# A change to a kernel

A Trainium2 kernel in raw Bass for eight cores. Each change is traced through the code before it is run; then its result is given, and at the end why.

## The inputs

The reference program's inputs, by name, type and shape, before any split over the cores:

~~~text
x: float32 [64, 128, 128]
adj: float32 [128, 128]
L0_gnn_Wg0: float32 [128, 128]
L0_gnn_bg0: float32 [128]
L0_gnn_Wg1: float32 [128, 128]
L0_gnn_bg1: float32 [128]
L0_gnn_Wih: float32 [4, 512, 128]
L0_gnn_Whh: float32 [4, 512, 128]
L0_gnn_bih: float32 [4, 512]
L0_gnn_bhh: float32 [4, 512]
L1_gnn_W1: float32 [128, 128]
L1_gnn_b1: float32 [128]
L1_gnn_W2: float32 [128, 128]
L1_gnn_b2: float32 [128]
L2_gnn_W: float32 [3, 128, 128]
L2_gnn_bias: float32 [128]
L3_gnn_Wqkv: float32 [128, 384]
L3_gnn_Wo: float32 [128, 128]
~~~

## The kernel

This version passes the check below. Parts that the changes do not touch are left out, as marked.

~~~python
from contextlib import ExitStack
import concourse.bass as bass
from concourse import mybir
F32 = mybir.dt.float32
ALU = mybir.AluOpType
ACT = mybir.ActivationFunctionType
AX = mybir.AxisListType
CORES = 8
N = 128
GB = 4
LANES = 2
GW = GB * N
SKIPS = 4
PTS = 8
H = N // 2
SEG = 8
REFINE = 2
SWEEPS = 2
LN_EPS = 1e-5
NEG = -1e30
TINY = 1e-30
SPLIT = 1e-10
ZERO = 1e-8
LEAST = 1e-17
NONE = 1e-31
RESCALE = 4
E2_MIN = 1e-14
CLUSTER = 0.25
GUARD = 1e-24
CLIP = 1e15
REC_MAX = 1e7
CUT = N // 8
EPS_LAPACK = 2.0 ** -24
NSTEP = N - 2
WIDTH = 4.0
FIRST_STEP = WIDTH / (N * PTS)
def build(nc, x, adj, Wg0, bg0, Wg1, bg1, Wih, Whh, bih, bhh, W1, b1, W2, b2, W3, b3, Wqkv, Wo, out):
    B = x.shape[0]
    assert B == LANES * GB
    T = B * N
    with ExitStack() as ctx:
        sbuf = lambda name, shape: ctx.enter_context(nc.sbuf_tensor(name, shape, F32))
        sem = lambda name: ctx.enter_context(nc.semaphore(name))
        bank = [ctx.enter_context(nc.psum_tensor(f"bank{i}", [128, 512], F32)) for i in range(8)]
        ident, ones, below, beside = (sbuf(n, [N, N]) for n in ("ident", "ones", "below", "beside"))
# ... lines 46 to 52 left out
        lap, deg_row, hs = sbuf("lap", [N, N]), sbuf("deg_row", [N, N]), sbuf("hs", [N, 8])
        BQ = sbuf("BQ", [N, 2, N])
        xrow = [sbuf(f"xrow{i}", [N, N]) for i in range(2)]
        inv_gam, gam_rep = sbuf("inv_gam", [N, N]), sbuf("gam_rep", [N, N])
        prod, upd = sbuf("prod", [N, 3]), sbuf("upd", [N, 2])
        terms_B = sbuf("terms_B", [N, N])
        hc = sbuf("hc", [N, 16])
        least_col, half_col = sbuf("least_col", [N, 1]), sbuf("half_col", [N, 1])
        junk_v, junk_a = sbuf("junk_v", [N, N]), sbuf("junk_a", [N, N])
        tail, sumsq, norm, sgn = (sbuf(n, [N, 1]) for n in ("tail", "sumsq", "norm", "sgn"))
        D_rep, E_rep, NE2 = sbuf("D_rep", [N, N]), sbuf("E_rep", [N, N]), sbuf("NE2", [N, N])
        QT = sbuf("QT", [N, N])
        shifts = sbuf("shifts", [N, PTS])
# ... lines 66 to 72 left out
        PAIRS = SEG // 2
# ... lines 74 to 79 left out
        QFB = sbuf("QFB", [N, 2, N])
        RFB = sbuf("RFB", [N, 2, N])
        gam, onehot, dxs = sbuf("gam", [N, N]), sbuf("onehot", [N, N]), sbuf("dxs", [N, N])
        zdn, zup, zt = sbuf("zdn", [N, N]), sbuf("zup", [N, N]), sbuf("zt", [N, N])
        AU, E, rec = sbuf("AU", [N, N]), sbuf("E", [N, N]), sbuf("rec", [N, N])
        es, sg = sbuf("es", [N, 64]), sbuf("sg", [N, 64])
        VT, U, UT = sbuf("VT", [N, N]), sbuf("U", [N, N]), sbuf("UT", [N, N])
# ... lines 87 to 94 left out
        NPG = 4 * SKIPS
# ... lines 96 to 109 left out
        G = matrices[:, 0:H // 2 * 8 * PTS].rearrange("p (j r c d f) -> p j r c d f", r=2, c=2, d=2, f=PTS)
# ... lines 111 to 121 left out
        e_vec, e_ten, e_pool = sem("e_vec"), sem("e_ten"), sem("e_pool")
        rows_done, rows_read = sem("rows_done"), sem("rows_read")
        wt_done, wt_read = sem("wt_done"), sem("wt_read")
        setup_done, setup_read = sem("setup_done"), sem("setup_read")
        (x_ready, w_ready, sgn_done, sumsq_done, norm_done, y_done, hh_own) = (sem(n) for n in
            ("x_ready", "w_ready", "sgn_done", "sumsq_done", "norm_done", "y_done", "hh_own"))
        factor_B_ready, terms_B_done, B_updated = (sem(n) for n in ("factor_B_ready", "terms_B_done", "B_updated"))
        gamma_set = sem("gamma_set")
        q_final, qt_done, qt_read = sem("q_final"), sem("qt_done"), sem("qt_read")
        NA = ("agg", "lin", "lin1", "mix")
        pA, rA = {n: sem("pA_" + n) for n in NA}, {n: sem("rA_" + n) for n in NA}
# ... lines 133 to 142 left out
        NB = ("back", "agg", "lin", "lout", "spec", "split0", "split1", "split2", "mixs", "xT", "qk", "val", "score",
# ... lines 144 to 147 left out
        LN = [{n: sem(f"ln{i}_{n}") for n in ("in", "stat", "aggr", "ve", "rstd", "shift", "out")} for i in range(4)]
        first_out, out_stored = sem("first_out"), sem("out_stored")
        FUNC = {0: ACT.Sigmoid, 1: ACT.Sigmoid, 2: ACT.Tanh, 3: ACT.Sigmoid}
        ORDER = {3: (0, 2, 3), 4: (0, 2, 1, 3)}
        lanes = range(LANES)
        FIRST, SECOND = range(GB // 2), range(GB // 2, GB)
# ... lines 154 to 159 left out
        FILL_FROM, PIECES = 4, {"agg": GB, "lin": 2 * GB, "lin1": 2 * GB, "mix": GB}
# ... lines 161 to 165 left out
        WEIGHTS_FROM, PER_WEIGHT = at + 4, 3
        SETUPS = 3
# ... lines 168 to 175 left out
        CMP_BEFORE = 1
        def windows(p, L, s):
            v4 = hid[:, :].rearrange("p (b t) -> p b t", t=N)[:, L * GB:(L + 1) * GB, 0:N // p * p]
            return v4.rearrange("p b (w q) -> p b w q", q=p)[:, :, :, s]
# ... lines 180 to 183 left out
        def _(sp):
# ... lines 185 to 197 left out
            sp.dma_start(b1_col[:, :], b1.unsqueeze(1)).then_inc(ld_w, 16)
            sp.dma_start(b2_rep[:, :], b2.unsqueeze(0).broadcast_to([N, N])).then_inc(ld_w, 16)
            sp.dma_start(b3_rep[:, :], b3.unsqueeze(0).broadcast_to([N, N])).then_inc(ld_w, 16)
            for L in lanes:
                for done, graphs in ((first_out, FIRST), (LN[3]["out"], SECOND))[::1 if L == 0 else -1]:
# ... lines 203 to 207 left out
        def _(act):
            act.wait_ge(rows_done, 1)
            act.activation(rows_row[:, :], bank[6][0:1, 0:N], ACT.Copy).then_inc(rows_read, 1)
            def take_up(name, L):
                k, func = {"agg": (0, ACT.Copy), "lin": (1, ACT.Relu), "lin1": (0, ACT.Copy), "mix": (1, ACT.Relu)}[name]
                src = bank_conv(L, k)[:, :]
                dst = {"agg": aggA[L][:, :], "lin": linA[L], "lin1": lin1A[L], "mix": hid[:, L * GW:(L + 1) * GW]}[name]
                act.wait_ge(pA[name], L + 1)
                act.activation(dst, by_graph(src) if name.startswith("lin") else src, func).then_inc(rA[name], 1)
            def take_weight(i):
                if i < 8:
                    act.wait_ge(wt_done, i + 1)
                    dst = (WihT if i < 4 else WhhT)[:, 4 * (i % 4):4 * (i % 4) + 4, :]
                    act.activation(dst, by_graph(bank_conv(i % 4 // 2, i % 2)[:, :]), ACT.Copy).then_inc(wt_read, 1)
                    return
                act.wait_ge(setup_done, i - 7)
                if i == 8:
                    act.activation(WqkvT[:, :, :], by_graph(bank_conv(0, 0)[:, 0:3 * N]), ACT.Copy).then_inc(setup_read, 1)
                elif i == 9:
                    act.activation(b_col[:, :], bank_conv(0, 1)[:, 0:NPG], ACT.Copy).then_inc(setup_read, 1)
                else:
                    act.activation(Wqk[:, :], bank_conv(1, 1)[:, 0:N], ACT.Copy).then_inc(setup_read, 1)
                    act.activation(Wvo[:, :], bank_conv(1, 1)[:, N:2 * N], ACT.Copy).then_inc(setup_read, 1)
            for k in range(NSTEP):
                q = k + 1
                act.wait_ge(x_ready, k + 1)
                act.activation(junk_a[:, q:N], xrow[k % 2][:, q:N], ACT.Square, accum_out=sumsq[:, :]).then_inc(sumsq_done, 1)
                if k > 0 and k % RESCALE == 0:
                    act.wait_ge(gamma_set, k // RESCALE)
                act.activation(sgn[:, :], inv_gam[:, k:k + 1], ACT.Sign, scale=ZERO, bias=xrow[k % 2][:, q:q + 1])\
                    .then_inc(sgn_done, 1)
                if k in evacuate_at:
                    take_up(*evacuate_at[k])
                if k in weight_at:
                    take_weight(weight_at[k])
                act.wait_ge(factor_B_ready, k + 1)
                if k > 0:
                    act.wait_ge(B_updated, k)
                act.activation(terms_B[:, q:N], xrow[k % 2][:, q:N], ACT.Copy, scale=upd[:, 0:1]).then_inc(terms_B_done, 1)
            act.wait_ge(qt_done, 1)
            act.activation(QT[:, :], bank[7][:, N:2 * N], ACT.Copy).then_inc(qt_read, 1)
            act.wait_ge(levels_set, 1)
            act.activation(G[:, PAIRS:H // 2, 0, 0, :, :], spread_n(slice(PAIRS, H // 2)), ACT.Copy).then_inc(levels_spread, 1)
            def tanh(q, p, w, L):
                act.wait_ge(c_done, LANES * q + L + 1)
                act.activation(tanhc[L][:, 0:w], cell[L][:, 0:w], ACT.Tanh).then_inc(tanh_done, 1)
            for q, (p, s, nw, ng, n0) in enumerate(stages):
                w = GB * nw
                for L in lanes:
                    if q > 0:
                        act.wait_ge(h_done, LANES * (q - 1) + L + 1)
                    for k, gate in enumerate(ORDER[ng]):
                        act.wait_ge(gate_done, n0 + L * ng + k + 1)
                        act.activation(gates[L][:, k, 0:w], bank[4 * L + k][:, 0:w], FUNC[gate],
                                       bias=b_col[:, 4 * (p - 1) + gate:4 * (p - 1) + gate + 1]).then_inc(gate_read, 1)
                    if L > 0:
                        tanh(q, p, w, L - 1)
                tanh(q, p, w, LANES - 1)
            for L in lanes:
                act.wait_ge(h_done, LANES * (len(stages) - 1) + L + 1)
                act.activation(HS[L], by_graph(hid[:, L * GW:(L + 1) * GW]), ACT.Copy).then_inc(hid_copied, 1)
            def evac(src_bank, name, dst, k, L, func=ACT.Copy, **kw):
                act.wait_ge(pB[name], L + 1)
                act.activation(dst[L], by_graph(src_bank(L, k)[:, :]), func, **kw).then_inc(rB[name], 1)
            def exponentials(L):
                for b in range(GB):
                    if b in (FIRST[0], SECOND[0]):
                        act.wait_ge(sm_max, 2 * L + b // len(FIRST) + 1)
                    ins = act.activation(SC[L][:, b, :], SC[L][:, b, :], ACT.Exp, bias=smax[L][:, b:b + 1],
                                         accum_out=ssum[L][:, b:b + 1])
                ins.then_inc(sm_exp, 1)
# ... lines 279 to 304 left out
        def _(pool):
# ... lines 306 to 316 left out
                               pattern=[[-1, N]], channel_multiplier=1).then_inc(const_ready, 1)
            pool.affine_select(out=below[:, :], in_=below[:, :], compare_op=ALU.is_gt, fill=0.0, base=0,
                               pattern=[[-1, N]], channel_multiplier=1).then_inc(const_ready, 1)
            pool.affine_select(out=beside[:, :], in_=beside[:, :], compare_op=ALU.not_equal, fill=SPLIT, base=-1,
                               pattern=[[-1, N]], channel_multiplier=1).then_inc(consts_set, 1)
            pool.wait_ge(consts_set, 10)
            pool.affine_select(out=beside[:, :], in_=beside[:, :], compare_op=ALU.not_equal, fill=SPLIT, base=1,
                               pattern=[[-1, N]], channel_multiplier=1).then_inc(const_ready, 1)
            for t, fill in ((half_ident, 0.5), (off_diag, 0.0)):
                pool.affine_select(out=t[:, :], in_=t[:, :], compare_op=ALU.not_equal, fill=fill, base=0,
# ... lines 327 to 332 left out
            pool.wait_ge(e_pool, 3)
            pool.tensor_tensor(adj3T[:, 2 * N:3 * N], adjT[:, :], adj3T[:, 0:N], ALU.subtract).then_inc(e_pool, 1)
            pool.wait_ge(e_pool, 4)
            pool.tensor_tensor(adj3T[:, 2 * N:3 * N], adj3T[:, 2 * N:3 * N], adj3T[:, N:2 * N], ALU.subtract)\
                .then_inc(e_pool, 1)
            pool.affine_select(out=mask[:, :], in_=adj_sb[:, :], compare_op=ALU.is_ge, fill=NEG, base=0,
                               pattern=[[-1, N]], channel_multiplier=1).then_inc(e_pool, 1)
            for k in range(NSTEP):
                q = k + 1
                pool.wait_ge(sumsq_done, k + 1)
                pool.tensor_tensor(norm[:, :], sumsq[:, :], half_col[:, :], ALU.pow).then_inc(norm_done, 1)
                pool.wait_ge(terms_B_done, k + 1)
                pool.tensor_tensor(BQ[:, 0, q:N], BQ[:, 0, q:N], terms_B[:, q:N], ALU.add).then_inc(B_updated, 1)
            muls = 0
            def hidden(q, p, s, nw, ng, L):
                pool.wait_ge(tanh_done, LANES * q + L + 1)
                o, tc = gates[L][:, ng - 1, 0:GB * nw], tanhc[L][:, 0:GB * nw]
                if s < p - 1:
                    dst = hprev[L][:, 0:GB * nw]
                else:
                    dst = windows(p, L, s)
                    o, tc = (a.rearrange("p (b w) -> p b w", w=nw) for a in (o, tc))
                pool.tensor_tensor(dst, o, tc, ALU.mult).then_inc(h_done, 1)
            for q, (p, s, nw, ng, n0) in enumerate(stages):
                for L in lanes:
                    c = cell[L][:, 0:GB * nw]
                    gi, gg, gf = (gates[L][:, k, 0:GB * nw] for k in range(3))
                    pool.wait_ge(gate_read, n0 + L * ng + (2 if s == 0 else 3))
                    if s == 0:
                        pool.tensor_tensor(c, gi, gg, ALU.mult).then_inc(c_done, 1)
# ... lines 363 to 371 left out
            def root(i, L):
                pool.wait_ge(LN[i]["ve"], L + 1)
                pool.tensor_tensor(rstd[i][L][:, :], ve[i][L][:, :], nhalf[:, 0:GB], ALU.pow).then_inc(LN[i]["rstd"], 1)
# ... lines 375 to 393 left out
        def _(pe):
# ... lines 395 to 444 left out
            def weights(i):
                if i == 0:
                    pe.wait_ge(rA["mix"], LANES)
                    pe.wait_ge(ld_lstm, 64)
                    pe.wait_ge(ld_w, 16 * 8)
                if i < 8:
                    if i >= 4:
                        pe.wait_ge(wt_read, i - 3)
                    for m in range(4):
                        mm = pe.transpose(bank_conv(i % 4 // 2, i % 2)[:, m * N:(m + 1) * N], wnat[:, 4 * i + m, :],
                                          ident[:, :])
                    mm.then_inc(wt_done, 1)
                elif i == 8:
                    pe.wait_ge(wt_read, 5)
                    for m in range(3):
                        mm = pe.transpose(bank_conv(0, 0)[:, m * N:(m + 1) * N], Wqkv_sb[:, m, :], ident[:, :])
                    mm.then_inc(setup_done, 1)
                elif i == 9:
                    pe.wait_ge(wt_read, 6)
                    pe.matmul(bank_conv(0, 1)[:, 0:NPG], b_nat[:, 0, :], ident[0:NPG, 0:NPG], start=True, stop=False)
                    pe.matmul(bank_conv(0, 1)[:, 0:NPG], b_nat[:, 1, :], ident[0:NPG, 0:NPG], start=False, stop=True)\
                        .then_inc(setup_done, 1)
                else:
                    pe.wait_ge(wt_read, 8)
                    pe.wait_ge(setup_read, 1)
                    pe.matmul(bank_conv(1, 1)[:, 0:N], WqkvT[:, 0, :], WqkvT[:, 1, :], start=True, stop=True)
                    pe.matmul(bank_conv(1, 1)[:, N:2 * N], WqkvT[:, 2, :], Wo_sb[:, :], start=True, stop=True)\
                        .then_inc(setup_done, 1)
            conv = convolutions()
            for k in range(NSTEP):
                q = k + 1
                z = 2 if k % RESCALE == RESCALE - 1 else 1
                if k > 0:
                    pe.wait_ge(B_updated, k)
                pe.wait_ge(w_ready, k + 1)
                pe.matmul(bank_y[k % 2][:, q:N], prod[:, z:z + 1].broadcast_to([N, N]), BQ[:, 0, q:N], start=True, stop=True)\
                    .then_inc(y_done, 1)
                if k >= FILL_FROM:
                    next(conv, None)
                if k + 1 in weight_at:
                    weights(weight_at[k + 1])
            pe.wait_ge(B_updated, NSTEP)
            pe.wait_ge(q_final, 1)
            pe.matmul(bank[2][:, 0:1], BQ[:, 0, N - 1:N].broadcast_to([N, N]), BQ[:, 1, N - 1:N], start=True, stop=True)
            pe.transpose(bank[7][:, N:2 * N], BQ[:, 1, :], ident[:, :]).then_inc(qt_done, 1)
            pe.wait_ge(qt_read, 2)
            pe.wait_ge(setup_read, 4)
# ... lines 492 to 523 left out
            def keep_clock(times):
                for _ in range(times):
                    pe.matmul(bank[1][:, 0:N], ident[:, :], ident[:, :], start=True, stop=True)
            pe.wait_ge(vec_ready, 1)
            pe.transpose(bank[3][:, 0:N], zt[:, :], ident[:, :]).then_inc(e_ten, 1)
            pe.wait_ge(lam_in, 1)
            pe.matmul(bank[7][:, 0:N], ones[:, :], deg_row[:, :], start=True, stop=True).then_inc(lam_out, 1)
# ... lines 531 to 533 left out
            for r in range(REFINE):
                pe.wait_ge(rf_in, 3 * r + 1)
                pe.matmul(bank[4][:, 0:N], lap[:, :], U[:, :], start=True, stop=True).then_inc(rf_AU, 1)
                pe.matmul(bank[3][:, 0:N], U[:, :], U[:, :], start=True, stop=True).then_inc(rf_S, 1)
                pe.wait_ge(rf_in, 3 * r + 2)
                pe.matmul(bank[5][:, 0:N], U[:, :], AU[:, :], start=True, stop=True).then_inc(rf_C, 1)
                pe.wait_ge(rf_in, 3 * r + 3)
                pe.matmul(bank[4][:, 0:N], UT[:, :], E[:, :], start=True, stop=True).then_inc(rf_UE, 1)
# ... lines 542 to 549 left out
            def each(banks, name, k, L, lhsT, rhs, waits):
                for s in waits:
                    pe.wait_ge(s, L + 1)
                for b in range(GB):
                    o = banks(L, k)[:, b * N:(b + 1) * N]
                    if rhs is None:
                        mm = pe.transpose(o, lhsT[L][:, b, :], ident[:, :])
                    else:
                        mm = pe.matmul(o, lhsT[L][:, b, :], rhs(b), start=True, stop=True)
                mm.then_inc(pB[name], 1)
            def whole(banks, name, k, L, lhsT, src, waits):
                for s in waits:
                    pe.wait_ge(s, L + 1)
                pe.matmul(banks(L, k)[:, :], lhsT, flat(src[L]), start=True, stop=True).then_inc(pB[name], 1)
            adj_k = lambda k: (lambda b: adj3T[:, k * N:(k + 1) * N])
            def split(k, L):
                banks, place = ((bank2, 0), (bank2, 1), (bank1, 1))[k]
                each(banks, f"split{k}", place, L, X3, adj_k(k), [LN[1]["out"]])
            def mix_split(L):
                for k in range(3):
                    pe.wait_ge(rB[f"split{k}"], L + 1)
                for b in range(GB):
                    for k, Y in enumerate((Y0, Y1, Y2)):
                        mm = pe.matmul(bank2(L, 1)[:, b * N:(b + 1) * N], Y[L][:, b, :], W3_sb[:, k, :],
                                       start=k == 0, stop=k == 2)
                mm.then_inc(pB["mixs"], 1)
# ... lines 576 to 591 left out
            def query_key(L):
                whole(bank2, "qk", 1, L, Wqk[:, :], XT, [rB["xT"]])
            def value(L):
                each(bank2, "val", 0, L, XT, lambda b: Wvo[:, :], [])
            def score(L):
                each(bank2, "score", 1, L, XM, lambda b: XT[L][:, b, :], [rB["qk"]])
            def attend_T(L):
                each(bank2, "attT", 0, L, SC, None, [sm_exp, rB["val"]])
            def attend(L):
                each(bank2, "att", 1, L, Y0, lambda b: VV[L][:, b, :], [rB["attT"]])
# ... lines 602 to 616 left out
        def _(v):
            n = [0]
            def step(ins):
                n[0] += 1
                ins.then_inc(e_vec, 1)
                v.wait_ge(e_vec, n[0])
# ... lines 623 to 636 left out
            step(v.tensor_scalar(lap[:, :], lap[:, :], hs[:, 6:7], None, ALU.mult))
            v.wait_ge(e_ten, 2)
            step(v.tensor_tensor(lap[:, :], lap[:, :], bank[1][:, 0:N], ALU.mult))
            Bm, Q = BQ[:, 0, :], BQ[:, 1, :]
            step(v.tensor_copy(Q, ident[:, :]))
            v.wait_ge(e_ten, 3)
            step(v.tensor_tensor(lap[:, :], lap[:, :], bank[0][:, 0:N], ALU.add))
            step(v.scalar_tensor_tensor(Bm, lap[:, :], 0.5, beside[:, :], ALU.mult, ALU.add))
            step(v.tensor_scalar(lap[:, :], lap[:, :], 0.5, None, ALU.mult))
            v.memset(E_rep[:, N - 1:N], 0.0)
            for P in (polys, poly1):
# ... lines 648 to 653 left out
            v.wait_ge(e_ten, 4)
            v.tensor_copy(xrow[0][:, :], bank[7][:, 0:N]).then_inc(x_ready, 1)
            own_count = 0
            def own(ins):
                nonlocal own_count
                own_count += 1
                ins.then_inc(hh_own, 1)
                return own_count
            alone, turned, neg_sgn, neg_pivot, neg_v, beta_v, c, vy, step_y, beta_big = (hc[:, i:i + 1] for i in range(10))
            shifted = hc[:, 11:13]
            at_Q = 0
            def update_Q(x_q, k):
                return own(v.scalar_tensor_tensor(Q[:, k + 1:N], x_q, upd[:, 1:2], Q[:, k + 1:N], ALU.mult, ALU.add))
            for k in range(NSTEP):
                q = k + 1
                row, nxt = xrow[k % 2], xrow[(k + 1) % 2]
# ... lines 670 to 672 left out
                rescale = k % RESCALE == RESCALE - 1
                gamma = gam_rep[:, k:k + 1]
                beta = beta_big if rescale else inv_gam[:, k + 1:k + 2]
                if k > 0:
                    v.wait_ge(hh_own, at_upd)
                    at_Q = update_Q(before, k - 1)
                if rescale:
                    at_Q = own(v.reciprocal(gamma, inv_gam[:, k:k + 1]))
                elif k > 0 and k % RESCALE == 0:
                    v.tensor_tensor(inv_gam[:, k:k + 1], beta_big, gam_rep[:, k - 1:k], ALU.mult).then_inc(gamma_set, 1)
                v.wait_ge(x_ready, k + 1)
                at_tail = own(v.scalar_tensor_tensor(AU[:, q + 1:N], row[:, q + 1:N], 1.0, row[:, q + 1:N], ALU.mult, ALU.mult,
                                                     accum_out=tail[:, :]))
                if k > 0:
                    v.wait_ge(hh_own, at_Q)
                z = 2 if rescale else 1
                v.scalar_tensor_tensor(zt[:, q:N], Q[:, q:N], gamma if rescale else 1.0, x_q, ALU.mult, ALU.mult,
                                       accum_out=prod[:, z:z + 1]).then_inc(w_ready, 1)
                v.wait_ge(hh_own, at_tail)
                at_alone = own(v.tensor_scalar(alone, tail[:, :], NONE, 2.0, ALU.is_le, ALU.mult))
                if k > 0:
                    v.wait_ge(B_updated, k)
                own(v.scalar_tensor_tensor(dxs[:, q:N], Bm[:, q:N], 1.0, x_q, ALU.mult, ALU.mult, accum_out=prod[:, 0:1]))
                v.wait_ge(hh_own, at_alone)
                at_turned = own(v.scalar_tensor_tensor(turned, alone, -1.0, pivot, ALU.add, ALU.mult))
                if rescale:
                    v.wait_ge(w_ready, k + 1)
                    own(v.tensor_tensor(prod[:, 1:2], prod[:, 2:3], inv_gam[:, k:k + 1], ALU.mult))
                else:
                    v.reciprocal(gamma, inv_gam[:, k:k + 1])
                v.wait_ge(hh_own, at_turned)
                v.wait_ge(sgn_done, k + 1)
                at_neg_pivot = own(v.tensor_tensor(neg_pivot, turned, sgn[:, :], ALU.mult))
                at_sgn = own(v.scalar_tensor_tensor(neg_sgn, alone, -1.0, sgn[:, :], ALU.add, ALU.mult))
                v.wait_ge(hh_own, at_neg_pivot)
                v.wait_ge(norm_done, k + 1)
                at_neg_v = own(v.tensor_tensor(neg_v, neg_pivot, norm[:, :], ALU.subtract))
                v.wait_ge(hh_own, at_sgn)
                at_beta = own(v.tensor_tensor(beta, norm[:, :], neg_sgn, ALU.mult))
                v.wait_ge(hh_own, at_neg_v)
                at_beta_v = own(v.scalar_tensor_tensor(beta_v, neg_v, -1e-18, norm[:, :], ALU.add, ALU.mult))
                v.wait_ge(hh_own, at_beta)
                at_v = own(v.tensor_tensor(pivot, pivot, beta, ALU.subtract))
                own(v.tensor_tensor(shifted, BQ[:, :, q], beta.broadcast_to([N, 2]), ALU.mult))
                v.wait_ge(hh_own, at_beta_v)
                at_c = own(v.reciprocal(c, beta_v))
                v.wait_ge(hh_own, at_v)
                v.wait_ge(y_done, k + 1)
                at_vy = own(v.scalar_tensor_tensor(junk_v[:, q:N], y, 1.0, x_q, ALU.mult, ALU.mult, accum_out=vy))
                v.wait_ge(hh_own, at_c)
                v.scalar_tensor_tensor(upd[:, 0:1], prod[:, 0:1], shifted[:, 0:1], c, ALU.subtract, ALU.mult)\
                    .then_inc(factor_B_ready, 1)
                v.wait_ge(hh_own, at_vy)
                at_step_y = own(v.tensor_tensor(step_y, vy, c, ALU.mult))
                at_upd = own(v.scalar_tensor_tensor(upd[:, 1:2], prod[:, 1:2], shifted[:, 1:2], c, ALU.subtract, ALU.mult))
                v.wait_ge(hh_own, at_step_y)
                v.scalar_tensor_tensor(nxt[:, q:N], x_q, step_y, y, ALU.mult, ALU.add).then_inc(x_ready, 1)
            v.wait_ge(hh_own, at_upd)
            at_Q = update_Q(x_q, k)
            v.wait_ge(hh_own, at_Q)
            v.sem_inc(q_final, 1)
            step(v.reciprocal(gam_rep[:, NSTEP:N - 1], inv_gam[:, NSTEP:N - 1]))
            for i in range(2):
                v.tensor_tensor(D_rep[:, i:N - 1:2], xrow[i][:, i:N - 1:2], gam_rep[:, i:N - 1:2], ALU.mult)
            v.tensor_tensor(E_rep[:, NSTEP:N - 1], xrow[NSTEP % 2][:, N - 1:N], gam_rep[:, NSTEP:N - 1], ALU.mult)
            step(v.tensor_tensor(E_rep[:, 0:NSTEP], inv_gam[:, 1:N - 1], gam_rep[:, 0:NSTEP], ALU.mult))
            step(v.tensor_copy(E_rep[:, RESCALE - 1:NSTEP:RESCALE], inv_gam[:, RESCALE:N - 1:RESCALE]))
            v.wait_ge(qt_done, 1)
            step(v.tensor_copy(D_rep[:, N - 1:N], bank[2][:, 0:1]))
            v.sem_inc(qt_read, 1)
            step(v.scalar_tensor_tensor(sizes[:, 1:N + 1], E_rep[:, :], -1.0, E_rep[:, :], ALU.mult, ALU.max))
            step(v.tensor_tensor(zup[:, :], sizes[:, 1:N + 1], sizes[:, 0:N], ALU.add))
# ... lines 745 to 759 left out
            v.tensor_scalar(level_n[:, 0, 1:N], NE2[:, 0:N - 1], E2_MIN, -1.0, ALU.max, ALU.mult)
            v.tensor_scalar(level_n[:, 1, :], NE2[:, ::-1], E2_MIN, -1.0, ALU.max, ALU.mult).then_inc(levels_set, 1)
            v.memset(es[:, 2:3], FIRST_STEP)
            step(v.tensor_scalar(es[:, 3:4], iota_p[:, :], WIDTH / N, es[:, 0:1], ALU.mult, ALU.add))
            step(v.tensor_scalar(shifts[:, :], steps_f[:, :], FIRST_STEP, es[:, 3:4], ALU.mult, ALU.add))
            class Link:
                def __init__(self, sem):
                    self.sem, self.c = sem, 0
                def __call__(self, ins):
                    self.c += 1
                    ins.then_inc(self.sem, 1)
                    v.wait_ge(self.sem, self.c)
                def mark(self, ins):
                    self.c += 1
                    ins.then_inc(self.sem, 1)
                    return self.c
                def need(self, mark):
                    v.wait_ge(self.sem, mark)
                def end(self):
                    v.sem_clear(range(self.sem.num, self.sem.num + 1))
            def sweep():
# ... lines 781 to 800 left out
                SEGS = H // SEG
                def neighbours(s_, half):
                    levels = slice(SEG // 2 * half, SEG // 2 * (half + 1))
                    lower, upper = (polys[:, s_, 1 + i + levels.start:1 + i + levels.stop, :] for i in range(2))
                    return v.tensor_tensor(cmpb[:, :, :].rearrange("p (s t d) f -> p s t (d f)", t=SEG, d=2)[:, s_, levels, :],
                                           lower, upper, ALU.mult)
                for i in range(5):
                    build(0, i)
                for s_ in range(SEGS):
                    P = polys[:, s_, :, :]
# ... lines 811 to 982 left out
            def norm_stats(i, src, L, graphs=range(GB)):
                v.wait_ge(LN[i]["in"], L + 1)
                for b in graphs:
                    ins = v.bn_stats(stats[L][:, b, :], src[L][:, b, :])
                if GB - 1 in graphs:
                    ins.then_inc(LN[i]["stat"], 1)
            def norm_aggr(i, L):
                v.wait_ge(LN[i]["stat"], L + 1)
                for b in range(GB):
                    ins = v.bn_aggr(mv[i][L][:, b, :], stats[L][:, b, :])
                ins.then_inc(LN[i]["aggr"], 1)
            def norm_eps(i, L):
                v.wait_ge(LN[i]["aggr"], L + 1)
                v.tensor_scalar(ve[i][L][:, :], mv[i][L][:, :, 1], LN_EPS, None, ALU.add).then_inc(LN[i]["ve"], 1)
            def norm_scale(i, src, dst, L, graphs=range(GB)):
                v.wait_ge(LN[i]["rstd"], L + 1)
                for b in graphs:
                    ins = v.tensor_scalar(dst[L][:, b, :], src[L][:, b, :], mv[i][L][:, b, 0:1],
                                          rstd[i][L][:, b:b + 1], ALU.subtract, ALU.mult)
                if GB - 1 in graphs:
                    ins.then_inc(LN[i]["out"], 1)
            def residual(L):
                v.wait_ge(pB["back"], L + 1)
                v.wait_ge(ld_x[L], 16)
                v.tensor_tensor(X1[L], by_graph(bank1(L, 0)[:, :]), xs[L], ALU.add).then_inc(LN[0]["in"], 1)
# ... lines 1008 to 1090 left out
            Z = bank[3][:, 0:N]
# ... lines 1092 to 1129 left out
            def add_up(name, i, banks, k, src, dst, bias, L):
                v.wait_ge(pB[name], L + 1)
                v.wait_ge(bias, L + 1)
                v.tensor_tensor(dst[L], by_graph(banks(L, k)[:, :]), src[L], ALU.add).then_inc(LN[i]["in"], 1)
                norm_stats(i, dst, L)
            def spread(i, L):
                norm_aggr(i, L)
                norm_eps(i, L)
# ... lines 1138 to 1160 left out
            def weigh(L):
                v.wait_ge(sm_exp, L + 1)
                v.reciprocal(srec[L][:, :], ssum[L][:, :]).then_inc(sm_rec, 1)
            def attended(L):
                v.wait_ge(sm_rec, L + 1)
                v.wait_ge(pB["att"], L + 1)
                for b in range(GB):
                    ins = v.scalar_tensor_tensor(X2[L][:, b, :], bank2(L, 1)[:, b * N:(b + 1) * N],
                                                 srec[L][:, b:b + 1], X2[L][:, b, :], ALU.mult, ALU.add)
                ins.then_inc(LN[3]["in"], 1)
            def last_shift(L):
                v.wait_ge(LN[3]["rstd"], L + 1)
                v.scalar_tensor_tensor(shift[L][:, :], mv[3][L][:, :, 0], -1.0, rstd[3][L][:, :], ALU.mult, ALU.mult)\
                    .then_inc(LN[3]["shift"], 1)
# ... lines 1175 to 1186 left out
SPLIT_INPUT = "x"
INPUTS = ("x", "adj", "L0_gnn_Wg0", "L0_gnn_bg0", "L0_gnn_Wg1", "L0_gnn_bg1", "L0_gnn_Wih", "L0_gnn_Whh", "L0_gnn_bih",
          "L0_gnn_bhh", "L1_gnn_W1", "L1_gnn_b1", "L1_gnn_W2", "L1_gnn_b2", "L2_gnn_W", "L2_gnn_bias", "L3_gnn_Wqkv",
          "L3_gnn_Wo")
def kernel(**inputs):
# ... lines 1192 to 1198 left out
    for name in INPUTS:
# ... lines 1200 to 1203 left out
        args.append(nc.dram_tensor(f"in_{name}", parts[0].shape, mybir.dt.from_np(whole.dtype), kind="ExternalInput").ap())
    args.append(nc.dram_tensor("out", (graphs, N, N), F32, kind="ExternalOutput").ap())
# ... lines 1206 to 1209 left out
~~~

## The check

Each version is built for the chip and then run in the instruction-level simulator with its race detector on. The run must end, and the outputs must be finite and agree with the reference within bounds. A version can fail by a data race, a semaphore race, a deadlock, NaN or inf, wrong values, a read of memory that it has not written, or a refusal by the build. The simulator fills memory that was never written with NaN and refuses most reads of bytes that still belong to an earlier tile.

## Change 1, to the kernel above

~~~diff
--- before.py
+++ after.py
@@ -24,6 +24,7 @@
 LEAST = 1e-17
 NONE = 1e-31
 RESCALE = 4
+SCALE = 4.0
 E2_MIN = 1e-14
 CLUSTER = 0.25
 GUARD = 1e-24
@@ -53,13 +54,14 @@
         lap, deg_row, hs = sbuf("lap", [N, N]), sbuf("deg_row", [N, N]), sbuf("hs", [N, 8])
         BQ = sbuf("BQ", [N, 2, N])
         xrow = [sbuf(f"xrow{i}", [N, N]) for i in range(2)]
+        Q = bank[2][:, 0:N]
         inv_gam, gam_rep = sbuf("inv_gam", [N, N]), sbuf("gam_rep", [N, N])
         prod, upd = sbuf("prod", [N, 3]), sbuf("upd", [N, 2])
         terms_B = sbuf("terms_B", [N, N])
         hc = sbuf("hc", [N, 16])
         least_col, half_col = sbuf("least_col", [N, 1]), sbuf("half_col", [N, 1])
-        junk_v, junk_a = sbuf("junk_v", [N, N]), sbuf("junk_a", [N, N])
-        tail, sumsq, norm, sgn = (sbuf(n, [N, 1]) for n in ("tail", "sumsq", "norm", "sgn"))
+        junk_v, junk_a, junk_t = (sbuf(n, [N, N]) for n in ("junk_v", "junk_a", "junk_t"))
+        tail, sumsq, norm = (sbuf(n, [N, 1]) for n in ("tail", "sumsq", "norm"))
         D_rep, E_rep, NE2 = sbuf("D_rep", [N, N]), sbuf("E_rep", [N, N]), sbuf("NE2", [N, N])
         QT = sbuf("QT", [N, N])
         shifts = sbuf("shifts", [N, PTS])
@@ -123,10 +125,9 @@
         rows_done, rows_read = sem("rows_done"), sem("rows_read")
         wt_done, wt_read = sem("wt_done"), sem("wt_read")
         setup_done, setup_read = sem("setup_done"), sem("setup_read")
-        (x_ready, w_ready, sgn_done, sumsq_done, norm_done, y_done, hh_own) = (sem(n) for n in
-            ("x_ready", "w_ready", "sgn_done", "sumsq_done", "norm_done", "y_done", "hh_own"))
-        factor_B_ready, terms_B_done, B_updated = (sem(n) for n in ("factor_B_ready", "terms_B_done", "B_updated"))
-        gamma_set = sem("gamma_set")
+        (x_ready, w_ready, tail_done, sumsq_done, norm_done, y_done, hh_own) = (sem(n) for n in
+            ("x_ready", "w_ready", "tail_done", "sumsq_done", "norm_done", "y_done", "hh_own"))
+        upd_ready, terms_B_done, B_updated = (sem(n) for n in ("upd_ready", "terms_B_done", "B_updated"))
         q_final, qt_done, qt_read = sem("q_final"), sem("qt_done"), sem("qt_read")
         NA = ("agg", "lin", "lin1", "mix")
         pA, rA = {n: sem("pA_" + n) for n in NA}, {n: sem("rA_" + n) for n in NA}
@@ -228,22 +229,24 @@
                 else:
                     act.activation(Wqk[:, :], bank_conv(1, 1)[:, 0:N], ACT.Copy).then_inc(setup_read, 1)
                     act.activation(Wvo[:, :], bank_conv(1, 1)[:, N:2 * N], ACT.Copy).then_inc(setup_read, 1)
+            def terms_of_B(k):
+                act.wait_ge(upd_ready, k + 1)
+                act.activation(terms_B[:, k + 1:N], xrow[k % 2][:, k + 1:N], ACT.Copy, scale=upd[:, 0:1])\
+                    .then_inc(terms_B_done, 1)
             for k in range(NSTEP):
                 q = k + 1
+                if k > 0:
+                    terms_of_B(k - 1)
                 act.wait_ge(x_ready, k + 1)
-                act.activation(junk_a[:, q:N], xrow[k % 2][:, q:N], ACT.Square, accum_out=sumsq[:, :]).then_inc(sumsq_done, 1)
-                if k > 0 and k % RESCALE == 0:
-                    act.wait_ge(gamma_set, k // RESCALE)
-                act.activation(sgn[:, :], inv_gam[:, k:k + 1], ACT.Sign, scale=ZERO, bias=xrow[k % 2][:, q:q + 1])\
-                    .then_inc(sgn_done, 1)
+                act.activation(junk_a[:, q:N], xrow[k % 2][:, q:N], ACT.Square, scale=0.5, accum_out=sumsq[:, :])\
+                    .then_inc(sumsq_done, 1)
+                act.activation(junk_t[:, q + 1:N], xrow[k % 2][:, q + 1:N], ACT.Square, scale=0.5, accum_out=tail[:, :])\
+                    .then_inc(tail_done, 1)
                 if k in evacuate_at:
                     take_up(*evacuate_at[k])
                 if k in weight_at:
                     take_weight(weight_at[k])
-                act.wait_ge(factor_B_ready, k + 1)
-                if k > 0:
-                    act.wait_ge(B_updated, k)
-                act.activation(terms_B[:, q:N], xrow[k % 2][:, q:N], ACT.Copy, scale=upd[:, 0:1]).then_inc(terms_B_done, 1)
+            terms_of_B(NSTEP - 1)
             act.wait_ge(qt_done, 1)
             act.activation(QT[:, :], bank[7][:, N:2 * N], ACT.Copy).then_inc(qt_read, 1)
             act.wait_ge(levels_set, 1)
@@ -317,10 +320,10 @@
                                pattern=[[-1, N]], channel_multiplier=1).then_inc(const_ready, 1)
             pool.affine_select(out=below[:, :], in_=below[:, :], compare_op=ALU.is_gt, fill=0.0, base=0,
                                pattern=[[-1, N]], channel_multiplier=1).then_inc(const_ready, 1)
-            pool.affine_select(out=beside[:, :], in_=beside[:, :], compare_op=ALU.not_equal, fill=SPLIT, base=-1,
+            pool.affine_select(out=beside[:, :], in_=beside[:, :], compare_op=ALU.not_equal, fill=SCALE * SPLIT, base=-1,
                                pattern=[[-1, N]], channel_multiplier=1).then_inc(consts_set, 1)
             pool.wait_ge(consts_set, 10)
-            pool.affine_select(out=beside[:, :], in_=beside[:, :], compare_op=ALU.not_equal, fill=SPLIT, base=1,
+            pool.affine_select(out=beside[:, :], in_=beside[:, :], compare_op=ALU.not_equal, fill=SCALE * SPLIT, base=1,
                                pattern=[[-1, N]], channel_multiplier=1).then_inc(const_ready, 1)
             for t, fill in ((half_ident, 0.5), (off_diag, 0.0)):
                 pool.affine_select(out=t[:, :], in_=t[:, :], compare_op=ALU.not_equal, fill=fill, base=0,
@@ -337,12 +340,15 @@
                 .then_inc(e_pool, 1)
             pool.affine_select(out=mask[:, :], in_=adj_sb[:, :], compare_op=ALU.is_ge, fill=NEG, base=0,
                                pattern=[[-1, N]], channel_multiplier=1).then_inc(e_pool, 1)
+            def update_B(k):
+                pool.wait_ge(terms_B_done, k + 1)
+                pool.tensor_tensor(BQ[:, 0, k + 1:N], BQ[:, 0, k + 1:N], terms_B[:, k + 1:N], ALU.add).then_inc(B_updated, 1)
             for k in range(NSTEP):
-                q = k + 1
+                if k > 0:
+                    update_B(k - 1)
                 pool.wait_ge(sumsq_done, k + 1)
                 pool.tensor_tensor(norm[:, :], sumsq[:, :], half_col[:, :], ALU.pow).then_inc(norm_done, 1)
-                pool.wait_ge(terms_B_done, k + 1)
-                pool.tensor_tensor(BQ[:, 0, q:N], BQ[:, 0, q:N], terms_B[:, q:N], ALU.add).then_inc(B_updated, 1)
+            update_B(NSTEP - 1)
             muls = 0
             def hidden(q, p, s, nw, ng, L):
                 pool.wait_ge(tanh_done, LANES * q + L + 1)
@@ -474,9 +480,9 @@
             for k in range(NSTEP):
                 q = k + 1
                 z = 2 if k % RESCALE == RESCALE - 1 else 1
+                pe.wait_ge(w_ready, k + 1)
                 if k > 0:
                     pe.wait_ge(B_updated, k)
-                pe.wait_ge(w_ready, k + 1)
                 pe.matmul(bank_y[k % 2][:, q:N], prod[:, z:z + 1].broadcast_to([N, N]), BQ[:, 0, q:N], start=True, stop=True)\
                     .then_inc(y_done, 1)
                 if k >= FILL_FROM:
@@ -485,7 +491,7 @@
                     weights(weight_at[k + 1])
             pe.wait_ge(B_updated, NSTEP)
             pe.wait_ge(q_final, 1)
-            pe.matmul(bank[2][:, 0:1], BQ[:, 0, N - 1:N].broadcast_to([N, N]), BQ[:, 1, N - 1:N], start=True, stop=True)
+            pe.matmul(bank[7][:, 2 * N:2 * N + 1], BQ[:, 0, N - 1:N].broadcast_to([N, N]), BQ[:, 1, N - 1:N], start=True, stop=True)
             pe.transpose(bank[7][:, N:2 * N], BQ[:, 1, :], ident[:, :]).then_inc(qt_done, 1)
             pe.wait_ge(qt_read, 2)
             pe.wait_ge(setup_read, 4)
@@ -637,11 +643,11 @@
             step(v.tensor_scalar(lap[:, :], lap[:, :], hs[:, 6:7], None, ALU.mult))
             v.wait_ge(e_ten, 2)
             step(v.tensor_tensor(lap[:, :], lap[:, :], bank[1][:, 0:N], ALU.mult))
-            Bm, Q = BQ[:, 0, :], BQ[:, 1, :]
+            Bm = BQ[:, 0, :]
             step(v.tensor_copy(Q, ident[:, :]))
             v.wait_ge(e_ten, 3)
             step(v.tensor_tensor(lap[:, :], lap[:, :], bank[0][:, 0:N], ALU.add))
-            step(v.scalar_tensor_tensor(Bm, lap[:, :], 0.5, beside[:, :], ALU.mult, ALU.add))
+            step(v.scalar_tensor_tensor(Bm, lap[:, :], 0.5 * SCALE, beside[:, :], ALU.mult, ALU.add))
             step(v.tensor_scalar(lap[:, :], lap[:, :], 0.5, None, ALU.mult))
             v.memset(E_rep[:, N - 1:N], 0.0)
             for P in (polys, poly1):
@@ -659,10 +665,10 @@
                 own_count += 1
                 ins.then_inc(hh_own, 1)
                 return own_count
-            alone, turned, neg_sgn, neg_pivot, neg_v, beta_v, c, vy, step_y, beta_big = (hc[:, i:i + 1] for i in range(10))
-            shifted = hc[:, 11:13]
-            at_Q = 0
+            at_least, half_turned, flipped, quarter_norm_v, c, xy, neg_vy, step_y, beta_big = (hc[:, i:i + 1] for i in range(9))
+            diff = hc[:, 10:12]
             def update_Q(x_q, k):
+                v.wait_ge(upd_ready, k + 1)
                 return own(v.scalar_tensor_tensor(Q[:, k + 1:N], x_q, upd[:, 1:2], Q[:, k + 1:N], ALU.mult, ALU.add))
             for k in range(NSTEP):
                 q = k + 1
@@ -673,72 +679,68 @@
                 rescale = k % RESCALE == RESCALE - 1
                 gamma = gam_rep[:, k:k + 1]
                 beta = beta_big if rescale else inv_gam[:, k + 1:k + 2]
+                none = NONE * (SCALE if k < RESCALE else SCALE ** 3)
+                at_zt = 0
                 if k > 0:
-                    v.wait_ge(hh_own, at_upd)
-                    at_Q = update_Q(before, k - 1)
+                    at_zt = update_Q(before, k - 1)
                 if rescale:
-                    at_Q = own(v.reciprocal(gamma, inv_gam[:, k:k + 1]))
+                    at_zt = own(v.reciprocal(gamma, inv_gam[:, k:k + 1]))
                 elif k > 0 and k % RESCALE == 0:
-                    v.tensor_tensor(inv_gam[:, k:k + 1], beta_big, gam_rep[:, k - 1:k], ALU.mult).then_inc(gamma_set, 1)
+                    at_zt = own(v.tensor_scalar(inv_gam[:, k:k + 1], beta_big, gam_rep[:, k - 1:k], SCALE, ALU.mult, ALU.mult))
                 v.wait_ge(x_ready, k + 1)
-                at_tail = own(v.scalar_tensor_tensor(AU[:, q + 1:N], row[:, q + 1:N], 1.0, row[:, q + 1:N], ALU.mult, ALU.mult,
-                                                     accum_out=tail[:, :]))
-                if k > 0:
-                    v.wait_ge(hh_own, at_Q)
+                if at_zt > 0:
+                    v.wait_ge(hh_own, at_zt)
                 z = 2 if rescale else 1
-                v.scalar_tensor_tensor(zt[:, q:N], Q[:, q:N], gamma if rescale else 1.0, x_q, ALU.mult, ALU.mult,
+                v.scalar_tensor_tensor(zt[:, q:N], Q[:, q:N], gamma if rescale else 1.0 / SCALE, x_q, ALU.mult, ALU.mult,
                                        accum_out=prod[:, z:z + 1]).then_inc(w_ready, 1)
-                v.wait_ge(hh_own, at_tail)
-                at_alone = own(v.tensor_scalar(alone, tail[:, :], NONE, 2.0, ALU.is_le, ALU.mult))
+                at_g = own(v.scalar_tensor_tensor(at_least, inv_gam[:, k:k + 1], -SCALE * ZERO, pivot, ALU.mult, ALU.is_le))
                 if k > 0:
                     v.wait_ge(B_updated, k)
-                own(v.scalar_tensor_tensor(dxs[:, q:N], Bm[:, q:N], 1.0, x_q, ALU.mult, ALU.mult, accum_out=prod[:, 0:1]))
-                v.wait_ge(hh_own, at_alone)
-                at_turned = own(v.scalar_tensor_tensor(turned, alone, -1.0, pivot, ALU.add, ALU.mult))
+                at_prod = own(v.scalar_tensor_tensor(dxs[:, q:N], Bm[:, q:N], 1.0 / SCALE, x_q, ALU.mult, ALU.mult,
+                                                     accum_out=prod[:, 0:1]))
+                v.wait_ge(hh_own, at_g)
+                at_half = own(v.scalar_tensor_tensor(half_turned, at_least, -0.5, pivot, ALU.add, ALU.mult))
+                v.wait_ge(tail_done, k + 1)
+                at_flipped = own(v.scalar_tensor_tensor(flipped, tail[:, :], none, at_least, ALU.is_le, ALU.is_equal))
+                v.wait_ge(hh_own, at_half)
+                at_half = own(v.scalar_tensor_tensor(half_turned, tail[:, :], none, half_turned, ALU.is_gt, ALU.mult))
                 if rescale:
                     v.wait_ge(w_ready, k + 1)
-                    own(v.tensor_tensor(prod[:, 1:2], prod[:, 2:3], inv_gam[:, k:k + 1], ALU.mult))
-                else:
-                    v.reciprocal(gamma, inv_gam[:, k:k + 1])
-                v.wait_ge(hh_own, at_turned)
-                v.wait_ge(sgn_done, k + 1)
-                at_neg_pivot = own(v.tensor_tensor(neg_pivot, turned, sgn[:, :], ALU.mult))
-                at_sgn = own(v.scalar_tensor_tensor(neg_sgn, alone, -1.0, sgn[:, :], ALU.add, ALU.mult))
-                v.wait_ge(hh_own, at_neg_pivot)
+                    at_prod = own(v.tensor_scalar(prod[:, 1:2], prod[:, 2:3], inv_gam[:, k:k + 1], 1.0 / SCALE,
+                                                  ALU.mult, ALU.mult))
+                v.wait_ge(y_done, k + 1)
+                at_xy = own(v.scalar_tensor_tensor(junk_v[:, q:N], y, 1.0 / SCALE, x_q, ALU.mult, ALU.mult, accum_out=xy))
                 v.wait_ge(norm_done, k + 1)
-                at_neg_v = own(v.tensor_tensor(neg_v, neg_pivot, norm[:, :], ALU.subtract))
-                v.wait_ge(hh_own, at_sgn)
-                at_beta = own(v.tensor_tensor(beta, norm[:, :], neg_sgn, ALU.mult))
-                v.wait_ge(hh_own, at_neg_v)
-                at_beta_v = own(v.scalar_tensor_tensor(beta_v, neg_v, -1e-18, norm[:, :], ALU.add, ALU.mult))
-                v.wait_ge(hh_own, at_beta)
-                at_v = own(v.tensor_tensor(pivot, pivot, beta, ALU.subtract))
-                own(v.tensor_tensor(shifted, BQ[:, :, q], beta.broadcast_to([N, 2]), ALU.mult))
-                v.wait_ge(hh_own, at_beta_v)
-                at_c = own(v.reciprocal(c, beta_v))
-                v.wait_ge(hh_own, at_v)
-                v.wait_ge(y_done, k + 1)
-                at_vy = own(v.scalar_tensor_tensor(junk_v[:, q:N], y, 1.0, x_q, ALU.mult, ALU.mult, accum_out=vy))
-                v.wait_ge(hh_own, at_c)
-                v.scalar_tensor_tensor(upd[:, 0:1], prod[:, 0:1], shifted[:, 0:1], c, ALU.subtract, ALU.mult)\
-                    .then_inc(factor_B_ready, 1)
-                v.wait_ge(hh_own, at_vy)
-                at_step_y = own(v.tensor_tensor(step_y, vy, c, ALU.mult))
-                at_upd = own(v.scalar_tensor_tensor(upd[:, 1:2], prod[:, 1:2], shifted[:, 1:2], c, ALU.subtract, ALU.mult))
-                v.wait_ge(hh_own, at_step_y)
+                v.wait_ge(hh_own, max(at_half, at_flipped))
+                at_norm_v = own(v.scalar_tensor_tensor(quarter_norm_v, norm[:, :], half_turned, sumsq[:, :], ALU.mult, ALU.add))
+                at_beta = own(v.scalar_tensor_tensor(beta, flipped, -0.5, norm[:, :], ALU.add, ALU.mult))
+                v.wait_ge(hh_own, at_norm_v)
+                at_c = own(v.reciprocal(c, quarter_norm_v))
+                v.wait_ge(hh_own, max(at_beta, at_xy, at_prod))
+                at_vy = own(v.scalar_tensor_tensor(neg_vy, y[:, 0:1], beta, xy, ALU.mult, ALU.subtract))
+                at_v = own(v.scalar_tensor_tensor(pivot, beta, -SCALE, pivot, ALU.mult, ALU.add))
+                own(v.scalar_tensor_tensor(diff[:, 1:2], Q[:, q:q + 1], beta, prod[:, 1:2], ALU.mult, ALU.subtract))
+                at_diff = own(v.scalar_tensor_tensor(diff[:, 0:1], Bm[:, q:q + 1], beta, prod[:, 0:1], ALU.mult, ALU.subtract))
+                v.wait_ge(hh_own, max(at_c, at_vy))
+                at_step = own(v.tensor_tensor(step_y, neg_vy, c, ALU.mult))
+                v.wait_ge(hh_own, max(at_v, at_diff))
+                v.tensor_scalar(upd[:, :], diff, c, None, ALU.mult).then_inc(upd_ready, 1)
+                v.wait_ge(hh_own, at_step)
                 v.scalar_tensor_tensor(nxt[:, q:N], x_q, step_y, y, ALU.mult, ALU.add).then_inc(x_ready, 1)
-            v.wait_ge(hh_own, at_upd)
             at_Q = update_Q(x_q, k)
             v.wait_ge(hh_own, at_Q)
-            v.sem_inc(q_final, 1)
-            step(v.reciprocal(gam_rep[:, NSTEP:N - 1], inv_gam[:, NSTEP:N - 1]))
+            v.tensor_copy(BQ[:, 1, :], Q).then_inc(q_final, 1)
+            step(v.reciprocal(gam_rep[:, 0:N - 1], inv_gam[:, 0:N - 1]))
             for i in range(2):
-                v.tensor_tensor(D_rep[:, i:N - 1:2], xrow[i][:, i:N - 1:2], gam_rep[:, i:N - 1:2], ALU.mult)
-            v.tensor_tensor(E_rep[:, NSTEP:N - 1], xrow[NSTEP % 2][:, N - 1:N], gam_rep[:, NSTEP:N - 1], ALU.mult)
+                v.scalar_tensor_tensor(D_rep[:, i:N - 1:2], xrow[i][:, i:N - 1:2], 1.0 / SCALE, gam_rep[:, i:N - 1:2],
+                                       ALU.mult, ALU.mult)
+            v.tensor_scalar(E_rep[:, NSTEP:N - 1], gam_rep[:, NSTEP:N - 1], xrow[NSTEP % 2][:, N - 1:N], 1.0 / SCALE,
+                            ALU.mult, ALU.mult)
             step(v.tensor_tensor(E_rep[:, 0:NSTEP], inv_gam[:, 1:N - 1], gam_rep[:, 0:NSTEP], ALU.mult))
-            step(v.tensor_copy(E_rep[:, RESCALE - 1:NSTEP:RESCALE], inv_gam[:, RESCALE:N - 1:RESCALE]))
+            step(v.tensor_scalar(E_rep[:, RESCALE - 1:NSTEP:RESCALE], inv_gam[:, RESCALE:N - 1:RESCALE], 1.0 / SCALE, None,
+                                 ALU.mult))
             v.wait_ge(qt_done, 1)
-            step(v.tensor_copy(D_rep[:, N - 1:N], bank[2][:, 0:1]))
+            step(v.tensor_scalar(D_rep[:, N - 1:N], bank[7][:, 2 * N:2 * N + 1], 1.0 / SCALE, None, ALU.mult))
             v.sem_inc(qt_read, 1)
             step(v.scalar_tensor_tensor(sizes[:, 1:N + 1], E_rep[:, :], -1.0, E_rep[:, :], ALU.mult, ALU.max))
             step(v.tensor_tensor(zup[:, :], sizes[:, 1:N + 1], sizes[:, 0:N], ALU.add))
~~~

### Trace

1. The diff in order.
   - Constant `SCALE = 4.0`.
   - `Q` moves from `BQ[:, 1, :]` to PSUM `bank[2][:, 0:N]`.
   - `junk_t` is added and `sgn` dropped. Semaphores `tail_done` and `upd_ready` are added; `sgn_done`, `gamma_set` and `factor_B_ready` are dropped.
   - ACT: `terms_of_B(k-1)` moves to the head of trip k. `Square` runs with scale 0.5 into `sumsq` and `tail`.
   - Pool: `beside` fill is scaled, and `update_B(k-1)` comes first in trip k.
   - PE: two waits are swapped, and the last dot product moves to `bank[7][:, 256:257]`.
   - Vector: the loop body and the D/E extraction are rewritten. `hc` is sliced into nine columns plus `diff` at 10:12.

2. Scaling. With a the true row and g = `inv_gam[:, k]`, x = 4ag. ACT gives `sumsq` = X²/4 and Pool gives `norm` = X/2, where X = |x|. `beta` is ±0.5·X/2 = X/4, so `pivot` becomes x1 − 4·beta. `quarter_norm_v` is X²/4 + (X/2)(|x1|/2), a quarter of vᵀv/2, and `c` is its reciprocal. `diff` is B[:,q]·beta − Bx/4 = −Bv/4, so times `c` it is the right update. `step_y` follows the same form.

3. Rescale trips, k=3. `gamma` = 1/g gives `prod[:,2]` = 4Qa, so y = 16·(Qa)ᵀB and the next g must be 4b. At k=4 `inv_gam[:,4]` = beta_big·gam_rep[:,3]·4 = 4b, and E is later divided by 4. `prod[:,1]` = prod[:,2]·g/4 agrees with the ordinary trips. `none` has factor 4 below k=4 and 64 after it, matching tails of 4a²g² and 4a²(4g)². Signs: x1 positive gives `at_least`=1, `flipped`=0 and negative beta; in the lone-pivot case beta is positive and v is about 0. The algebra holds.

4. Can `c` be infinite in the lone-pivot case? It is 4/X², where the old code had roughly 1/(1e-18·norm). `beside` keeps couplings at 4e-10, so one such step is safe. Successive ones inside one rescale window could shrink X², but that depends on the data and stays a small risk.

5. ACT and Pool reordering. Trip k=1: `terms_of_B(0)` waits `upd_ready` 1, given at the end of vector trip 0. Pool then raises `B_updated` to 1. Vector trip 1 waits for that before `dxs`. Middle trip k=60: `terms_of_B(60)` overwrites `terms_B` only after `upd_ready` 61. That follows `v.wait_ge(B_updated, 60)`, so `update_B(59)` has finished reading. Last: `terms_of_B(125)` and `update_B(125)` follow the loops and bring `B_updated` to 126, which PE awaits. No cycle forms.

6. Are `xrow`, `tail` and `norm` overwritten early? `nxt` in trip k reuses the row that `terms_of_B(k-1)` reads, and `B_updated` k closes that. `update_Q(before, k-1)` reads it too and is covered by `at_zt`. `tail` and `sumsq` are rewritten after `x_ready`, whose instruction follows the wait on `at_step`. That count is above `at_norm_v` and `at_flipped`, so their reads are complete.

7. Vector dependences. `hh_own` reaches a count only with all earlier increments, so each `max(...)` wait covers every listed producer. `upd` is covered by `v.wait_ge(upd_ready, k + 1)` in `update_Q`. `prod[:,1]` is rewritten after `y_done` and `at_diff` of the previous trip. Removing `gamma_set` leaves no waiter, because ACT no longer reads `inv_gam`.

8. Operand legality with Q in PSUM. The Trainium skill's PSUM page allows VectorE at most one tensor input from PSUM, pointer scalars not counting. `update_Q` takes Q with an SBUF row, `zt` takes Q with `x_q`, `diff` takes a Q column with `prod`, and `neg_vy` takes y with `xy`. Each has one, and the fp32 PSUM writes are allowed. PE reads only `BQ[:, 1, :]`, filled by `tensor_copy(...).then_inc(q_final, 1)`, and waits on `q_final`. Where `bank_conv` and `bank_y` lie is left out, so a clash with bank 2 during the loop cannot be judged.

9. End of the loop, bank 7. PE issues the matmul to `bank[7][:, 256:257]`, then the transpose to `bank[7][:, 128:256]` with `.then_inc(qt_done, 1)`. The two outputs use disjoint columns; clearing bits leaves data intact, so the values survive. Matmuls complete in order, so `qt_done` covers both.

10. Who reads them? ACT: `act.wait_ge(qt_done, 1)` then `act.activation(QT[:, :], bank[7][:, N:2 * N], ACT.Copy)`. Vector: `v.wait_ge(qt_done, 1)` then `v.tensor_scalar(D_rep[:, N - 1:N], bank[7][:, 2 * N:2 * N + 1], ...)`. Is one held behind the other? Each signals `qt_read` afterwards, and only PE waits for 2. ACT next waits on `levels_set`, which comes after both reads, and vector waits on nothing from ACT. Nothing orders the pair.

11. Does a pair of reads matter? Before the change vector read `bank[2]` and ACT read `bank[7]`, so banks were disjoint. Now both touch bank 7 in all four quadrants. The PSUM page in the Trainium skill counts ScalarE read against VectorE read on one bank and quadrant as a collision, even at disjoint columns, with wrong data for readers. Vector has several small chained operations before its wait, so the reads may or may not meet in time. The missing order exists on every schedule.

12. D/E extraction. `gam_rep[:, 0:N-1]` is recomputed whole under `step`, and all of `inv_gam[:, 0:127]` is written by k=125. The strides match: E columns 3, 7, ..., 123 pair with `inv_gam` 4, 8, ..., 124. This closes.

13. Weighing. The recurrence, its waits and its operands trace clean. The fault found is the unordered pair of accesses to bank 7 by ACT and vector after `qt_done`, a bank conflict. It ranks above the data-dependent infinity of step 4. The doubt left is whether the check reports two reads of one bank. The forecast is a failure by a bank conflict.

Verdict before the run: it fails with a data race (chance of passing: 42 in 100).

### Result

The version failed with a data race.

~~~text
PsumBankConflict: PSUM bank conflict (core 0): DVE READ(bank7) and the earlier Activation READ(bank7) both use PSUM bank 7, partitions 0-31, and nothing orders them: the earlier instruction is Activation instruction #400 and engine DVE is only synchronized with Activation instructions through #399.
Prior Instruction I-754 : ACT Activation wait:S[qt_done]>=1 out=[dt.float32@QT_set:[[128, 128], [1, 128]]] in=[dt.float32@bank7_set+128:[[512, 128], [1, 128]], 0, 1, 0] func=ActivationFunctionType.Copy  update:S[qt_read]++1
Current Instruction I-6932 : DVE TensorScalarPtr wait:S[qt_done]>=1 out=[dt.float32@D_rep_set+127:[[128, 128], [1, 1]]] in=[dt.float32@bank7_set+256:[[512, 128], [1, 1]], 0.25] op0=AluOpType.mult reverse0=False op1=AluOpType.bypass reverse1=False apply_transpose=False is_tensor_scalar_addr=False is_scalar_tensor_tensor=False is_tensor_tensor_scan=False negate_second_output=False  update:S[e_vec]++1
~~~

## Trying a fix

Step 11 found it. Activation instruction I-754 copies `bank7_set+128` to `QT`, DVE I-6932 reads `bank7_set+256` for `D_rep`, and both wait only for `qt_done`. DVE needs Activation's completed read, which its first `qt_read` increment signals; waiting for that leaves every PSUM placement alone.

~~~diff
--- before.py
+++ after.py
@@ -741,4 +741,5 @@
                                  ALU.mult))
             v.wait_ge(qt_done, 1)
+            v.wait_ge(qt_read, 1)
             step(v.tensor_scalar(D_rep[:, N - 1:N], bank[7][:, 2 * N:2 * N + 1], 1.0 / SCALE, None, ALU.mult))
             v.sem_inc(qt_read, 1)
~~~

The Activation copy alone can bring `qt_read` to 1, because vector's own `v.sem_inc(qt_read, 1)` follows the new wait. The two reads of bank 7 are therefore ordered, and PE still sees a total of 2. Activation waits for nothing from vector between `qt_done` and its copy, so no cycle forms. The risk left is a hidden fault later on, above all wrong values from the new scaling. Chance of passing: 86 in 100.

The patched version passed the check.

The pass confirms that ordering the vector read after Activation's copy removes the conflict, that `qt_read` still adds up for PE, and that the new scaling gives values within bounds; the patched version was not run on a chip. It cures the fault and gives up only the overlap of the two reads. Returning the product to `bank[2][:, 0:1]`, free once `q_final` is given, is another place to mend, not run.

## Why change 1 failed

The deciding rule, in the message and on the Trainium skill's PSUM page, goes by bank and partitions, so disjoint columns do not separate two reads by different engines. Before the change the last dot product sat in `bank[2][:, 0:1]`, away from the transpose, so one `qt_done` could release both readers.

On a chip, not run, the PSUM page says two such reads that meet raise `PSUM_COLLISION` and can return wrong data. Harm therefore depends on the two reads overlapping in time, which nothing prevents.

The trace in hindsight. The forecast was right. Steps 10 and 11 decided it: the two readers of bank 7 released by one `qt_done`, then the bank rule applied to disjoint columns. The result settles the doubt in step 13, "whether the check reports two reads of one bank"; it does.

Step 7 rests on "reaches a count only with all earlier increments": that holds because every `hh_own` increment comes from a vector instruction, and the vector queue is strict FIFO.

Step 4 left the reciprocal of a small X² open; the patched version keeps that line and passed on the test's inputs. Step 8 rested on left-out lines for `bank_conv` and `bank_y`; the patched version leaves `Q` in bank 2 and passed.

To carry over. When a PSUM result is moved to another bank, list every engine that reads or writes that bank around the same semaphore count; two engines whose accesses nothing orders, such as two released by one increment, need different banks, different 32-partition quadrants of the bank, or a wait between them, even for reads of disjoint columns.
